# Layer norm, Fourier-domain binding attention and a three-layer ternary network

A Trainium2 kernel in raw Bass for eight cores, and a series of changes to it. Each change is traced through the code, then its result is given.

Each core normalizes 512-token tiles of `x_extra` and `x_own`. The Gram matrix of the former gives a carry, and for each own tile the PE projects k, v and q in the frequency domain, the vector engine multiplies and scans them in `elementwise`, and the PE transforms the result back. Ternary weights are unpacked meanwhile in 48 units: the vector forms sums in `prepare`, the scalar converts them to fp8 and gpsimd stores them to `w0c`, `w1c` and `w2c`. Three layers then run as seven-product block multiplications, the last units being unpacked while these begin. PSUM results rotate through `singles[n % 4]` under `s_mm` and `s_ev`, input chunks through `xring` under `s_xc` and `s_xn`, and unit buffers in pairs under `s_pd`, `s_pa`, `s_po` and `s_ps`. All ordering between engines and DMA queues is written out as semaphore counts.

## The inputs

The reference program's inputs, by name, type and shape, before any split over the cores:

~~~text
L0_attn_x: float32 [4, 8192, 1024]
L0_attn_Wk: float32 [1024, 1024]
L0_attn_bk: float32 [1024]
L0_attn_Wv: float32 [1024, 1024]
L0_attn_bv: float32 [1024]
L0_attn_Wq: float32 [1024, 1024]
L0_attn_bq: float32 [1024]
L0_ffn_k0: bool [2048, 4096]
L0_ffn_k1: bool [4096, 4096]
L0_ffn_k2: bool [4096, 1024]
L0_ffn_s0: float32 []
L0_ffn_s1: float32 []
L0_ffn_s2: float32 []
~~~

## The kernel

This version passes the check below. Parts that the changes do not touch are left out, as marked.

~~~python
import math
import numpy as np
import ml_dtypes
from contextlib import ExitStack
import concourse.bass as bass
import concourse.mybir as mybir
from concourse.bass_utils import run_bass_kernel_spmd
from concourse.alu_op_type import AluOpType as OP
F32 = mybir.dt.float32
BF16 = mybir.dt.bfloat16
U8 = mybir.dt.uint8
U16 = mybir.dt.uint16
F16 = mybir.dt.float16
F8 = mybir.dt.float8e4
AF = mybir.ActivationFunctionType
BF = ml_dtypes.bfloat16
D = 1024
NB = 512
NMB = 4
NDK = 8
TST = 512
NTC = 4
NST = 8
TC = NST * TST
# ... lines 25 to 28 left out
PROJ = ("kR", "kI", "vR", "vI", "qR", "qI")
N_LN = 2 * NST
def ln_own(t):
    return t + NST
X_WIDE = (NST + 1) * NTC
def x_slot(c):
    return c % 10 if c < X_WIDE else (c - X_WIDE) % 6
def x_before(c):
    same = [e for e in range(c) if x_slot(e) == x_slot(c)]
    return len(same), same[-1] if same else None
N_FOLD = 12
W_BUF = (0, 1, 2, 3, 4, 0, 1, 2, 3, 4, 2, 3)
def w_before(n):
    same = [m for m in range(n) if W_BUF[m] == W_BUF[n]]
    return len(same), same[-1] if same else None
CH_BCOL = 32
CH_BROW = 33
CH_SCOL = 53
CH_CARRY = 54
CH_OWN = 55
CH_END = CH_OWN + 24 * NST
def ch_fold(n):
    return 4 * n + (5 if n >= 8 else 0)
def ch_own(t, i):
    return CH_OWN + 24 * t + i
def cols(mb, ri):
    at = mb // 2 * 512 + ri * 256 + mb % 2 * 128
    return slice(at, at + 128)
GRAM_A = ((0, 0, 512, 0, 0), (0, 512, 1024, 0, 512),
          (1, 128, 640, 1, 0), (1, 640, 1024, 1, 512), (7, 896, 1024, 1, 896),
          (2, 256, 768, 3, 0), (2, 768, 1024, 3, 512), (6, 768, 1024, 3, 768))
GRAM_B = ((4, 512, 1024, 2, 0), (3, 384, 896, 2, 512))
GRAM_C = ((3, 896, 1024, 0, 0), (5, 640, 1024, 0, 128))
LOWER = (((7, 0, 0), (6, 1, 0), (2, 1, 768)), ((5, 0, 0), (3, 0, 640), (4, 1, 0), (1, 1, 512)))
GSCALE = 2.0 ** -8
ORDER = ("P1", "P2", "P6", "P5", "P7", "P4", "P3")
BANK = {"P1": 0, "P6": 0, "P7": 0, "P4": 0, "P2": 1, "P5": 2, "P3": 2}
OPENS = ("P1", "P2", "P5")
LAYERS = [(0, 0), (1, 0)]
for _t in range(1, NST):
    LAYERS += [(0, _t), (2, _t - 1), (1, _t)]
LAYERS += [(2, NST - 1)]
PAIRS = (4, 4, 1)
CHUNKS = (28, 56, 14)
# ... lines 73 to 79 left out
N_STEP, N_QUAD, N_CHUNK = _s, _q, _c
RING = 6
C1 = 2.0 ** -8
def step_of(layer, t, pair, prod, q):
    return STEP0[(layer, t)] + 14 * pair + 2 * ORDER.index(prod) + q
def layer_end(layer, t):
    return STEP0[(layer, t)] + 14 * PAIRS[layer]
def c21_before(quad):
    n = [0, 0]
    for lay in LAYERS:
        k = min(max(quad - QUAD0[lay], 0), 2 * PAIRS[lay[0]])
        n[lay[0] == 2] += k
    return n
PROD_AT = {"P1": 0, "P2": 1, "P4": 2, "P7": 3, "P5": 4, "P3": 5, "P6": 6}
def chunk_used(n):
    lay = max((x for x in LAYERS if CHUNK0[x] <= n), key=lambda x: CHUNK0[x])
    i = n - CHUNK0[lay]
    if lay[0] == 0:
        return STEP0[lay] + 2 * i + 2
    if lay[0] == 1:
        return STEP0[lay] + i + 1
    return STEP0[lay] + 2 * (i // 2) + 2
UNITS = ([(0, mh, m) for mh in range(4) for m in range(2)]
         + [(1, mi, kq) for mi in range(8) for kq in range(4)]
         + [(2, kh, k) for kh in range(2) for k in range(4)])
HALF0 = [2 * u if u < 8 else u + 8 for u in range(len(UNITS) + 1)]
N_TERN, FIRST_UNITS = 8, 6
OWN_UNITS, _u = {}, FIRST_UNITS
for _t in range(1, NST):
    _n = 5 if 2 <= _t <= 3 else 4
    OWN_UNITS[_t] = range(_u, _u + _n)
    _u += _n
_places = [(0, 0, 3, 3)] + [(1, 0, p, i) for p in range(4) for i in (0, 1, 3)]
SUM_SPOTS = {p: _u + i for i, p in enumerate(_places[:-1])}
SPOTS = {p: _u + i for i, p in enumerate(_places[1:])}
assert _u + len(SPOTS) == len(UNITS)
TERN = (0, 0, 0, 1, 0, 1, 0, 1)
TERN_BEFORE = [max((x for x in range(u) if TERN[x] == TERN[u]), default=-1) for u in range(N_TERN)]
LATE = ((), (0,), (1,), (2, 3))
def host_consts():
    e = np.arange(512)[:, None].astype(np.float64)
    trig = np.zeros((2, 512, 512))
    G = np.zeros((NMB, 2, 128, 512))
    c = 1.0 / (D * np.sqrt(D))
    for eo in range(2):
        m = 2.0 * np.arange(256)[None, :] + eo
        trig[eo, :, :256] = np.cos(2 * np.pi * e * m / D)
        trig[eo, :, 256:] = -np.sin(2 * np.pi * e * m / D)
        g = np.stack([2 * c * np.cos(2 * np.pi * e * m / D).T, -2 * c * np.sin(2 * np.pi * e * m / D).T])
        if eo == 0:
            trig[0, :, 256] = (-1.0) ** np.arange(512)
# ... lines 131 to 136 left out
def build_nc():
    nc = bass.Bass("TRN2", target_bir_lowering=False)
    x_own = nc.dram_tensor("x_own", [TC, D], F32, kind="ExternalInput")
    x_extra = nc.dram_tensor("x_extra", [TC, D], F32, kind="ExternalInput")
    Wmat = nc.dram_tensor("Wmat", [N_FOLD, 128, NDK * 256], F32, kind="ExternalInput")
    bvec = nc.dram_tensor("bvec", [128, 3 * NDK], F32, kind="ExternalInput")
    kraw = nc.dram_tensor("kraw", [HALF0[-1], 128, 4 * 1024], U8, kind="ExternalInput")
    s0r = nc.dram_tensor("s0r", [128, 1], F32, kind="ExternalInput")
    s1r = nc.dram_tensor("s1r", [128, 1], F32, kind="ExternalInput")
    s2r = nc.dram_tensor("s2r", [128, 1], F32, kind="ExternalInput")
    maskr = nc.dram_tensor("maskr", [128, 1], F32, kind="ExternalInput")
    trigm = nc.dram_tensor("trigm", [D, 512], BF16, kind="ExternalInput")
    Gm = nc.dram_tensor("Gm", [D, 512], BF16, kind="ExternalInput")
    identm = nc.dram_tensor("identm", [128, 128], BF16, kind="ExternalInput")
    xn_dram = nc.dram_tensor("xn_dram", [TC, D], F16, kind="Internal")
    xnt_dram = nc.dram_tensor("xnt_dram", [NST, 128, NDK * TST], F16, kind="Internal")
    partial_dram = nc.dram_tensor("partial_dram", [TC, D], BF16, kind="Internal")
    w0c = nc.dram_tensor("w0c", [4, 7, 128, 2 * 4 * 256], F8, kind="Internal")
    w1c = nc.dram_tensor("w1c", [8, 7, 128, 16 * 256], F8, kind="Internal")
    w2c = nc.dram_tensor("w2c", [7, 2, 128, 8 * 512], F8, kind="Internal")
    out = nc.dram_tensor("out", [TC, D], F32, kind="ExternalOutput")
    es = ExitStack()
    def sem(name):
        return es.enter_context(nc.semaphore(name))
    def sb(name, shape, dt):
        return es.enter_context(nc.sbuf_tensor(name, shape, dt))
# ... lines 163 to 208 left out
    s_lv = sem("s_lv")
    s_prod = sem("s_prod")
    s_xav = sem("s_xav")
    s_tern = sem("s_tern")
# ... lines 213 to 240 left out
    pd = [es.enter_context(nc.psum_tensor(f"pd{i}", [128, 1024], F32))
# ... lines 242 to 245 left out
    def layout(part, *specs):
        made, pos = {}, 0
        with ExitStack() as stack:
            for at, name, shape, dt, size in specs:
                if at * 1024 > pos:
                    stack.enter_context(nc.sbuf_tensor(f"gap_{part}_{at}", [128, at * 1024 - pos], U8))
                made[name] = stack.enter_context(nc.sbuf_tensor(name, shape, dt))
                pos = (at + size) * 1024
        return made
# ... lines 255 to 326 left out
    def own_block(t):
        return xn_t if t else lb["xn_t0"]
    def layer_scale(layer):
        return (s_scales[:, 8:9], s_scales[:, 4:5], 1.0)[layer]
    def gram_done(eng):
        eng.wait_ge(s_gram, 7)
    def load_x(eng, c):
        L, j = c // NTC, c % NTC
        src, t = (x_extra, L) if L < NST else (x_own, L - NST)
        row = t * TST + j * 128
        if x_before(c)[0]:
            eng.wait_ge(s_xn, x_before(c)[1] + 1)
        if X_WIDE <= c < X_WIDE + 6:
            eng.wait_ge(s_wsd, 1 + max(n for n in range(N_FOLD) if W_BUF[n] == 2 + x_slot(c) // 2))
        eng.dma_start(xring[x_slot(c)][:], src.ap()[row:row + 128, :]).then_inc(s_xc[x_slot(c)], 16)
    def units_stored(eng, upto):
        for i in range(2):
            eng.wait_ge(s_po[i], 16 * ((upto + 1 - i) // 2))
            eng.wait_ge(s_ps[i], 16 * ((upto + 1 - i) // 2))
    @block.sync
    def _(sync):
        def write_own(t):
            sync.wait_ge(s_xn, 4 * (ln_own(t) + 1))
            sync.dma_start(
                xn_dram.ap()[t * TST:(t + 1) * TST, :].rearrange("(j p) d -> p j d", p=128),
                own_block(t)[:]).then_inc(s_xnw, 16)
# ... lines 353 to 364 left out
        def store_transposed(t):
            sync.wait_ge(s_xnt[t % 2], 16 * 8 * (t // 2 + 1))
            sync.dma_start(xnt_dram.ap()[t], xn_f[t % 2][:]).then_inc(s_xts[t % 2], 16)
        def load_w(n):
            if w_before(n)[0]:
                sync.wait_ge(s_wsd, w_before(n)[1] + 1)
            elif W_BUF[n] >= 2:
                sync.wait_ge(s_xn, X_WIDE if W_BUF[n] > 2 else NST * NTC)
            sync.dma_start(wtmp[W_BUF[n]][:], Wmat.ap()[n]).then_inc(s_w[W_BUF[n]], 16)
        for c in range(24):
# ... lines 375 to 430 left out
    def _(te):
        def free_bank(n):
            if n >= 4:
                te.wait_ge(s_ev, n - 3)
            return singles[n % 4]
        def gram_blocks(group, tb):
            xb = xn_x[:, tb * D:(tb + 1) * D]
            for g, (i, lo, hi, pair, at) in enumerate(group):
                mm = te.matmul(pd[pair][:, at:at + hi - lo], xb[:, i * 128:(i + 1) * 128], xb[:, lo:hi],
                               start=(tb == 0 and at % 512 == 0), stop=(tb == 31), skip_group_check=True)
                if tb == 31 and (g + 1 == len(group) or group[g + 1][3] != pair):
                    mm.then_inc(s_gram, 1)
# ... lines 443 to 487 left out
        def token_sums():
            te.wait_ge(s_xsh, 1)
            te.wait_ge(s_gv, 2)
            for h in range(2):
                at = pd[0][0:1, 512:1024] if h == 0 else pd[1][0:1, 0:512]
                te.matmul(at, one_t[:, 0:1], xsum_h[:, h * 512:(h + 1) * 512],
                          start=True, stop=True).then_inc(s_gram, 1)
        def lower_rows(rnd):
            for x in range(2):
                for j, pair, at in LOWER[rnd]:
                    if pair == x:
                        for i in range(j):
                            mm = te.matmul(pd[pair][:, at + i * 128: at + (i + 1) * 128],
                                           gram[:, i * D + j * 128: i * D + (j + 1) * 128],
                                           ident_t[:], start=True, stop=True)
                mm.then_inc(s_low, 1)
# ... lines 504 to 528 left out
        def project(t, i):
            p, ri = PROJ[i % 6]
            cs = cols(i // 6, "RI".index(ri))
            bank = free_bank(ch_own(t, i))
            for dk in range(NDK):
                mm = te.matmul(bank, sA[p][:, dk * D + cs.start: dk * D + cs.stop],
                               xn_f[t % 2][:, dk * TST:(dk + 1) * TST], start=(dk == 0), stop=(dk == NDK - 1))
            mm.then_inc(s_mm, 1)
        def carry_sums():
            acc = free_bank(CH_CARRY)
            def reduce(i):
                te.wait_ge(s_prod, i + 1)
                rows = slice(0, 128 if i < NDK else 1)
                for mb in range(NMB):
# ... lines 543 to 552 left out
            for i in range(NDK + 1):
                if i >= 2:
                    te.wait_ge(s_xav, i - 1)
                rows = slice(0, 128 if i < NDK else 1)
                for eo in range(2):
# ... lines 558 to 567 left out
            reduce(NDK)
        def inverse(t, tci):
            q = 4 * t + tci
            te.wait_ge(s_z, NMB * (t + 1))
# ... lines 572 to 578 left out
            for eo in range(2):
                for x in range(4):
                    mb, ri = 2 * eo + x // 2, x % 2
                    at = mb * D + ri * 512 + tci * 128
                    mm = te.matmul(pair[:, eo * 512:(eo + 1) * 512], z_t[t % 2][:, at:at + 128],
                                   sG[:, (2 * mb + ri) * 512:(2 * mb + ri + 1) * 512],
# ... lines 585 to 588 left out
        for t in range(NST):
            te.wait_ge(s_xnt[t % 2], 16 * 8 * (t // 2 + 1))
            for i in range(24):
                project(t, i)
                if t >= 1 and i in (17, 21):
                    for tci in range(2):
                        inverse(t - 1, tci + (2 if i == 21 else 0))
        for layer, t in LAYERS:
            if layer == 0:
# ... lines 598 to 602 left out
            for pair in range(PAIRS[layer]):
                for ip, prod_ in enumerate(ORDER):
                    for q in range(2):
                        quad = QUAD0[(layer, t)] + 2 * pair + q
                        bank = banks[BANK[prod_]][q]
                        if quad < 2 and prod_ in ("P1", "P2"):
                            te.wait_ge(s_sq, 4 * (NST - 1))
                        elif quad < 2 and prod_ == "P5":
                            te.wait_ge(s_ev, CH_END)
                        elif prod_ == "P1":
# ... lines 613 to 630 left out
                        if layer == 2:
                            for kt in range(16):
# ... lines 633 to 635 left out
                                mm = te.matmul(
                                    bank, r1[prod_][:, kt * 256 + q * 128: kt * 256 + (q + 1) * 128],
                                    ring[n % RING][:, (kt % 8) * 512:(kt % 8 + 1) * 512],
                                    start=(opens and kt == 0), stop=(closes and kt == 15),
                                    skip_group_check=True)
                        else:
# ... lines 642 to 645 left out
                            for mi in range(2):
                                for kt in range(nk):
# ... lines 648 to 655 left out
                                    at = base + kt * 256 + mi * 128
                                    mm = te.matmul(
                                        bank[:, mi * 256:(mi + 1) * 256], ring[n % RING][:, at:at + 128], rhs,
                                        start=(opens and kt == 0 and mi == 0),
                                        stop=(closes and kt == nk - 1 and mi == 1),
                                        skip_group_check=True)
                        mm.then_inc(s_step, 1)
                if (layer, t) == (0, 0):
                    for tci in LATE[pair]:
                        inverse(NST - 1, tci)
    @block.scalar
    def _(sc):
        na = 0
        def own(inst):
            nonlocal na
            inst.then_inc(s_act, 1)
            na += 1
        def normalize(L):
            b = L % 2
            sc.wait_ge(s_var, L + 1)
            own(sc.activation(var[b][:], var[b][:], AF.Ln, bias=cst_t[:, 0:1]))
            sc.wait_ge(s_act, na)
            own(sc.activation(rstd[b][:], var[b][:], AF.Exp, scale=cst_t[:, 1:2]))
            sc.wait_ge(s_act, na)
            for j in range(NTC):
                own(sc.activation(shift[b][:, j:j + 1], nmean[b][:, j:j + 1], AF.Copy,
                                  scale=rstd[b][:, j:j + 1]))
            sc.wait_ge(s_act, na)
            if L < NST:
                dst = xn_x[:, L * NTC * D:(L + 1) * NTC * D]
            else:
                t = L - NST
                dst = own_block(t)[:]
                if t == 1:
                    gram_done(sc)
                elif t >= 2:
                    sc.wait_ge(s_xnw, 16 * t)
            for j in range(NTC):
                c = NTC * L + j
                sc.activation(dst[:, j * D:(j + 1) * D], xring[x_slot(c)][:], AF.Identity,
                              scale=rstd[b][:, j:j + 1], bias=shift[b][:, j:j + 1]).then_inc(s_xn, 1)
                if c >= X_WIDE + 1 and c + 5 < NTC * N_LN:
                    load_x(sc, c + 5)
        def evict(n, dst, src, **kw):
            sc.wait_ge(s_mm, n + 1)
            sc.activation(dst, src, AF.Identity if kw else AF.Copy, **kw).then_inc(s_ev, 1)
        def convert(dst, src, scale, bias):
            at = 10 + (-4, -3, -1, 1).index(bias)
            return sc.activation(dst, src, AF.Identity, scale=scale, bias=s_scales[:, at:at + 1], saturate=False)
        def prepare_quarters(u):
            sc.wait_ge(s_tern, u + 1)
            if u >= 2:
                sc.wait_ge(s_po[u % 2], 16 * (u // 2))
            t = tern[TERN[u]]
            convert(w8q[u % 2][:, 0:2048], t[:, 0:2048], 1.0, -1)
            convert(w8q[u % 2][:, 2048:3072], t[:, 2048:3072], -1.0, 1).then_inc(s_pa0, 1)
        def prepare(u):
            scale = 2.0 if UNITS[u][0] else 1.0
            sc.wait_ge(s_pd, u + 1)
            if u >= 2:
                sc.wait_ge(s_ps[u % 2], 16 * (u // 2))
            convert(w8s[u % 2][:, 0:3072], sums[u % 2][:, 0:3072], scale, -4)
            convert(w8s[u % 2][:, 3072:4096], sums[u % 2][:, 3072:4096], scale, -3).then_inc(s_pa, 1)
        def gram_rows(done, i, lo, hi, pair, at):
            sc.wait_ge(s_gram, done)
            sc.activation(gram[:, i * D + lo:i * D + hi], pd[pair][:, at:at + hi - lo], AF.Copy,
                          scale=GSCALE).then_inc(s_ga, 1)
        def lower_row(rnd, j, at):
            sc.wait_ge(s_low, 2 * rnd + 1)
            sc.copy(gram[:, j * D:j * D + j * 128], pd[0][:, at:at + j * 128]).then_inc(s_la, 1)
        def evict_fold(n):
            for i in range(4):
                dm, eo = 2 * (n % 4) + i // 2, i % 2
                at = dm * D + eo * 512
                ch = ch_fold(n) + i
                evict(ch, sA["kvq"[n // 4]][:, at:at + 512], singles[ch % 4])
        sc.wait_ge(s_init, 1)
        for L in range(NST):
            normalize(L)
        gram_rows(1, 0, 0, 1024, 0, 0)
        gram_rows(3, 2, 256, 1024, 3, 0)
        gram_rows(3, 6, 768, 1024, 3, 768)
        gram_rows(4, 4, 512, 1024, 2, 0)
        normalize(ln_own(0))
        sc.wait_ge(s_xs, 32)
        sc.copy(xsum_h[:], xsum[:]).then_inc(s_xsh, 1)
        for n in range(4):
            evict_fold(n)
        for h, bank in enumerate((pd[0][0:1, 512:1024], pd[1][0:1, 0:512])):
            sc.wait_ge(s_gram, 6 + h)
            sc.activation(srow[0:1, h * 512:(h + 1) * 512], bank, AF.Copy, scale=GSCALE).then_inc(s_srow, 1)
        for n in range(4, 8):
            evict_fold(n)
        evict(CH_BCOL, bcol[:], singles[CH_BCOL % 4][:, 0:24])
        gram_done(sc)
        for b, p in enumerate("kv"):
            for eo in range(2):
                n = CH_BROW + 2 * b + eo
                evict(n, brow[p][0:1, eo * 512:(eo + 1) * 512], singles[n % 4][0:1, :])
        lower_row(0, 7, 0)
        evict_fold(8)
        evict_fold(9)
        lower_row(1, 5, 0)
        lower_row(1, 3, 640)
        evict_fold(10)
        prepare_quarters(0)
        evict_fold(11)
        evict(CH_SCOL, scol[:], singles[CH_SCOL % 4][:, 0:NDK])
        prepare(0)
        for i in range(NDK + 1):
            sc.wait_ge(s_q, i + 1)
            if i >= 2:
                sc.wait_ge(s_prod, i - 1)
            rows = slice(0, 128 if i < NDK else 1)
            sc.copy(xav[i % 2][rows, :], pd[i % 2][rows, :]).then_inc(s_xav, 1)
            if i in (1, 4):
                prepare_quarters(1 + i // 4)
            if i in (2, 5):
                prepare(1 + i // 4)
            if i == 7:
                normalize(ln_own(1))
        evict(CH_CARRY, red[:], singles[CH_CARRY % 4][:, 0:12])
        def evict_proj(t, i):
            mb, pr = i // 6, i % 6
            if t >= 1 and pr == 0:
                sc.wait_ge(s_z, NMB * (t - 1) + mb + 1)
            c = 3 * (2 * mb + pr % 2) + pr // 2
            n = ch_own(t, i)
            evict(n, proj[mb][:, pr * 512:(pr + 1) * 512], singles[n % 4], bias=bcol[:, c:c + 1], scale=1.0)
        def evict_inverse(t, tci):
            q = 4 * t + tci
            pair = pd[3] if t == NST - 1 else pd[q % 2]
            sc.wait_ge(s_ifft, q + 1)
            if q >= 4:
                sc.wait_ge(s_pw[q % 4], 16 * (q // 4))
            sc.copy(eo_t[q % 4][:], pair[:, :]).then_inc(s_eo, 1)
            if q >= 1:
                sc.wait_ge(s_sq, q)
            sc.activation(squares[:], pair[:, :], AF.Square, accum_out=S_t[:, q:q + 1]).then_inc(s_sq, 1)
        for i in range(24):
            evict_proj(0, i)
            if i in (1, 6, 13):
                prepare_quarters(3 + i // 6)
            if i in (3, 9, 16):
                prepare(3 + i // 8)
            if i == 22:
                normalize(ln_own(2))
        for t in range(1, NST):
            at = dict(zip((3, 9, 14, 17) if t == 1 else (3, 6, 14, 17, 20), OWN_UNITS[t]))
            for i in range(24):
                evict_proj(t, i)
                if t == 1 and i in (1, 6):
                    prepare_quarters(FIRST_UNITS + i // 6)
                if i == 22 and t + 2 < NST:
                    normalize(ln_own(t + 2))
                if i in (17, 21):
                    for tci in range(2):
                        evict_inverse(t - 1, tci + (2 if i == 21 else 0))
                if i in at:
                    prepare(at[i])
        for i in range(2):
            sc.wait_ge(s_xts[i], 16 * (NST // 2))
        for layer, t in LAYERS:
            scale = layer_scale(layer)
            if (layer, t) == (1, 0):
                for c in s_pw:
                    sc.wait_ge(c, 16 * NST)
            for pair in range(PAIRS[layer]):
                quads = [QUAD0[(layer, t)] + 2 * pair + q for q in range(2)]
                for i, (prod_, taken) in enumerate((("P1", s_c11), ("P6", s_c12), ("P7", s_c22))):
                    for q in range(2):
                        sc.wait_ge(s_step, step_of(layer, t, pair, prod_, q) + 1)
                        if quads[q] >= 2:
                            sc.wait_ge(taken, quads[q] - 1)
                        sc.activation(snap[i][q][:], banks[0][q], AF.Copy, scale=scale).then_inc(s_snap, 1)
                    if (layer, t, pair, i) in SPOTS:
                        prepare(SPOTS[(layer, t, pair, i)])
                if layer < 2:
                    r = r0 if layer == 0 else r1
# ... lines 835 to 839 left out
                if (layer, t, pair, 3) in SPOTS:
                    prepare(SPOTS[(layer, t, pair, 3)])
                if (layer, t) == (0, 0):
                    for tci in LATE[pair]:
                        evict_inverse(NST - 1, tci)
            if (layer, t) == (0, 0):
                sc.wait_ge(s_sq, 4 * NST)
# ... lines 847 to 850 left out
    def _(v):
        nv = 0
        def own(inst):
            nonlocal nv
            inst.then_inc(s_dve, 1)
            nv += 1
            return nv
# ... lines 858 to 860 left out
        v.wait_ge(s_dve, nv)
        v.memset(red[:], 0.0).then_inc(s_init, 1)
        def statistics(L):
            b = L % 2
            for j in range(NTC):
                c = NTC * L + j
                v.wait_ge(s_xc[x_slot(c)], 16 * (x_before(c)[0] + 1))
                for h in range(2):
                    own(v.bn_stats(stats[b][:, (2 * j + h) * 6:(2 * j + h + 1) * 6],
                                   xring[x_slot(c)][:, h * 512:(h + 1) * 512]))
            v.wait_ge(s_dve, nv)
            for j in range(NTC):
                own(v.bn_aggr(mv[b][:, 2 * j:2 * j + 2], stats[b][:, 12 * j:12 * (j + 1)]))
            v.wait_ge(s_dve, nv)
            if L >= 2:
                v.wait_ge(s_xn, NTC * (L - 1))
            pairs = mv[b][:].rearrange("p (j r) -> p r j", r=2)
            own(v.tensor_scalar(nmean[b][:], pairs[:, 0], -1.0, None, op0=OP.mult))
            v.wait_ge(s_dve, nv)
            v.tensor_copy(var[b][:], pairs[:, 1]).then_inc(s_var, 1)
        def halves(n):
            w, o = wtmp[W_BUF[n]], wsd[n % 2]
            v.wait_ge(s_w[W_BUF[n]], 16 * (w_before(n)[0] + 1))
            if n >= 2:
                v.wait_ge(s_mm, ch_fold(n - 2) + 4)
            own(v.tensor_add(o[:, 0:1024], w[:, 0:1024], w[:, 1024:2048]))
            v.wait_ge(s_dve, nv)
            v.tensor_sub(o[:, 1024:2048], w[:, 0:1024], w[:, 1024:2048]).then_inc(s_wsd, 1)
        def prepare(u):
            layer, h, i = UNITS[u][0], HALF0[u], u % 2
            if layer == 0:
                for x in (h, h + 1):
                    v.wait_ge(s_pl[x % 2], 16 * (x // 2 + 1))
                if TERN_BEFORE[u] >= 0:
                    v.wait_ge(s_pa0, TERN_BEFORE[u] + 1)
                    v.wait_ge(s_pd, TERN_BEFORE[u] + 1)
                src = tern[TERN[u]][:].bitcast(U16)
                v.scalar_tensor_tensor(src, raw_t[0][:].bitcast(U16), 257.0,
                                       raw_t[1][:].bitcast(U16), op0=OP.add, op1=OP.subtract).then_inc(s_tern, 1)
                v.wait_ge(s_tern, u + 1)
            else:
                v.wait_ge(s_pl[h % 2], 16 * (h // 2 + 1))
                src = raw_t[h % 2][:].bitcast(U16)
                q = w8q[i][:].bitcast(U16)
                v.wait_ge(s_po[i], 16 * (u // 2))
                own(v.tensor_scalar(q[:, 0:1024], src[:, 0:1024], -128.0, float(0xB8B8), op0=OP.mult, op1=OP.add))
                v.wait_ge(s_dve, nv)
                v.tensor_scalar(q[:, 1024:1536], src[:, 1024:1536], 128.0, float(0x3838),
                                op0=OP.mult, op1=OP.add).then_inc(s_pq, 1)
            f = 1.0 if layer else 2.0
            a11, a12, a22, a21 = (src[:, x * 512:(x + 1) * 512] for x in range(4))
            o7, o1, o4, o2 = (sums[i][:].bitcast(U16)[:, x * 512:(x + 1) * 512] for x in range(4))
            if u == 0:
                v.wait_ge(s_xnw, 16)
            if u >= 2:
                v.wait_ge(s_pa, u - 1)
            own(v.scalar_tensor_tensor(o1, a21, f * 0x0101, a22, op0=OP.add, op1=OP.add))
            own(v.scalar_tensor_tensor(o7, a11, f * 0x0202, a21, op0=OP.add, op1=OP.subtract))
            v.wait_ge(s_dve, nv)
            own(v.tensor_sub(o2, o1, a11))
            v.wait_ge(s_dve, nv)
            v.scalar_tensor_tensor(o4, a12, f * 0x0303, o2, op0=OP.add, op1=OP.subtract).then_inc(s_pd, 1)
        def gram_rows(done, i, lo, hi, pair, at):
            v.wait_ge(s_gram, done)
            v.tensor_scalar(gram[:, i * D + lo:i * D + hi], pd[pair][:, at:at + hi - lo], GSCALE, None,
                            op0=OP.mult).then_inc(s_gv, 1)
        def lower_row(rnd, j, at):
            v.wait_ge(s_low, 2 * rnd + 2)
            v.tensor_copy(gram[:, j * D:j * D + j * 128], pd[1][:, at:at + j * 128]).then_inc(s_lv, 1)
        for L in range(NST):
            statistics(L)
# ... lines 932 to 934 left out
        halves(1)
        statistics(ln_own(0))
        gram_rows(4, 3, 384, 896, 2, 512)
        gram_rows(5, 3, 896, 1024, 0, 0)
# ... lines 939 to 942 left out
        for i, val in enumerate((-4.0, -3.0, -1.0, 1.0)):
            own(v.memset(s_scales[:, 10 + i:11 + i], val))
        own(v.tensor_scalar(s_scales[:, 3:4], s_scales[:, 3:4], 1.0 / GSCALE, None, op0=OP.mult))
        v.wait_ge(s_dve, nv)
        for at in (7, 8):
# ... lines 948 to 952 left out
        own(v.tensor_mul(s_scales[:, 1:2], s_scales[:, 1:2], s_scales[:, 7:8]))
        v.wait_ge(s_dve, nv)
        own(v.tensor_mul(s_scales[:, 0:1], s_scales[:, 0:1], s_scales[:, 1:2]))
        v.wait_ge(s_dve, nv)
        own(v.tensor_mul(s_scales[:, 15:16], s_scales[:, 0:1], s_scales[:, 2:3]))
        v.wait_ge(s_bias, 16)
        b3 = braw[:].rearrange("p (b k) -> p b k", b=3)
        o3 = bsd[:].rearrange("p (e b k) -> p e b k", e=2, b=3)
        own(v.tensor_add(o3[:, 0], b3[:, :, 0:4], b3[:, :, 4:8]))
        v.wait_ge(s_dve, nv)
        v.tensor_sub(o3[:, 1], b3[:, :, 0:4], b3[:, :, 4:8]).then_inc(s_bsd, 1)
        for n in range(2, 10):
            halves(n)
        lower_row(0, 6, 0)
        lower_row(0, 2, 768)
        halves(10)
        halves(11)
        gram_done(v)
        own(v.memset(t16[:], TC * GSCALE))
        prepare(0)
        lower_row(1, 4, 0)
        lower_row(1, 1, 512)
        def products(i):
            rows = slice(0, 128 if i < NDK else 1)
            a = sA["k"][:, i * D:(i + 1) * D] if i < NDK else brow["k"][0:1, :]
            o = prod[i % 2]
            v.wait_ge(s_xav, i + 1)
            if i >= 2:
                v.wait_ge(s_red, i - 1)
            a4 = a.rearrange("p (e h c) -> p e h c", e=2, h=2)
            q4 = xav[i % 2][rows, :].rearrange("p (e h c) -> p e h c", e=2, h=2)
            o4 = o[rows, D:2 * D].rearrange("p (e h c) -> p e h c", e=2, h=2)
            own(v.tensor_mul(o[rows, 0:D], a, xav[i % 2][rows, :]))
            own(v.tensor_mul(o4[:, :, 0], a4[:, :, 1], q4[:, :, 0]))
            v.wait_ge(s_dve, nv)
            v.tensor_mul(o4[:, :, 1], a4[:, :, 0], q4[:, :, 1]).then_inc(s_prod, 1)
        for i in range(NDK + 1):
            products(i)
            if i in (0, 3):
                prepare(1 + i // 3)
            if i == 5:
                statistics(ln_own(1))
        v.wait_ge(s_ev, CH_CARRY + 1)
        own(v.tensor_copy(carry[:, 4:8], red[:, 4:8]))
        v.wait_ge(s_dve, nv)
        own(v.tensor_sub(red[:, 4:8], red[:, 0:4], red[:, 4:8]))
        own(v.tensor_copy(red[0:1, 8:9], carry[0:1, 4:5]))
        v.wait_ge(s_dve, nv)
        own(v.tensor_copy(red[0:1, 4:5], red[0:1, 0:1]))
        v.wait_ge(s_dve, nv)
        carry2 = carry[:].rearrange("p (m r) -> p r m", r=2)
        own(v.tensor_scalar(carry2[:, 0], red[:, 4:8], s_scales[:, 3:4], None, op0=OP.mult))
        own(v.tensor_scalar(carry2[:, 1], red[:, 8:12], s_scales[:, 3:4], None, op0=OP.mult))
        REAL, IMAG = slice(0, 512), slice(512, 1024)
        ROW0 = slice(0, 1)
        def elementwise(t, mb):
            k, kv, q = (proj[mb][:, i * D:(i + 1) * D] for i in range(3))
            x = mb % 2
            u, y, w = u_t[x], y_t[x], kv_t[x]
            z = z_t[t % 2][:, mb * D:(mb + 1) * D]
            v.wait_ge(s_ev, ch_own(t, 6 * mb + 5) + 1)
            v.wait_ge(s_dve, nv)
            own(v.tensor_mul(u[:], k, kv))
            own(v.tensor_mul(y[:, REAL], k[:, REAL], kv[:, IMAG]))
            own(v.tensor_mul(y[:, IMAG], k[:, IMAG], kv[:, REAL]))
            v.wait_ge(s_dve, nv)
            if mb == 0:
                own(v.tensor_copy(y[ROW0, REAL], u[ROW0, IMAG]))
                own(v.memset(y[ROW0, IMAG], 0.0))
                v.wait_ge(s_dve, nv)
                own(v.memset(u[ROW0, IMAG], 0.0))
                v.wait_ge(s_dve, nv)
            for h, (x, op, part) in enumerate(((u, OP.subtract, REAL), (y, OP.add, IMAG))):
                own(v.tensor_tensor_scan(w[:, part], x[:, REAL], x[:, IMAG],
                                         carry[:, 2 * mb + h:2 * mb + h + 1], op0=OP.add, op1=op))
            v.wait_ge(s_dve, nv)
            own(v.tensor_copy(carry[:, 2 * mb:2 * mb + 2], w[:].rearrange("p (r c) -> p c r", r=2)[:, 511]))
            a1 = own(v.tensor_mul(u[:], w[:], q))
            own(v.tensor_mul(y[:, REAL], w[:, IMAG], q[:, REAL]))
            a3 = own(v.tensor_mul(y[:, IMAG], w[:, REAL], q[:, IMAG]))
            if t >= 2:
                v.wait_ge(s_ifft, 4 * (t - 1))
            v.wait_ge(s_dve, a1)
            own(v.tensor_add(z[:, REAL], u[:, REAL], u[:, IMAG]))
            v.wait_ge(s_dve, a3)
            zs = v.tensor_sub(z[:, IMAG], y[:, REAL], y[:, IMAG])
            if mb == 0:
                own(zs)
                v.wait_ge(s_dve, nv)
                zs = v.tensor_copy(z[ROW0, :], u[ROW0, :])
            zs.then_inc(s_z, 1)
        def sums_of_xn(t):
# ... lines 1045 to 1051 left out
            own(v.tensor_sub(o["P6"], x4[:, 1, 1], x4[:, 0, 1]))
            v.wait_ge(s_dve, nv)
            own(v.tensor_sub(o["P7"], o["P6"], x4[:, 0, 0]))
            v.wait_ge(s_dve, nv)
            v.tensor_sub(o["P4"], o["P6"], x4[:, 1, 0]).then_inc(s_xnc, 1)
        prepare(3)
        prepare(4)
        elementwise(0, 0)
        prepare(5)
        elementwise(0, 1)
        statistics(ln_own(2))
        elementwise(0, 2)
        for u in OWN_UNITS[1][:2]:
            prepare(u)
        elementwise(0, 3)
        for t in range(1, NST):
            units = list(OWN_UNITS[t])
            elementwise(t, 0)
            for u in units[2:4]:
                prepare(u)
            elementwise(t, 1)
            for u in units[4:]:
                prepare(u)
            if t + 2 < NST:
                statistics(ln_own(t + 2))
            if t == NST - 1:
                v.wait_ge(s_pa0, N_TERN)
                sums_of_xn(0)
            elementwise(t, 2)
            if t + 1 < NST:
                for u in OWN_UNITS[t + 1][:2]:
                    prepare(u)
            elementwise(t, 3)
        for i in range(2):
            v.wait_ge(s_xts[i], 16 * (NST // 2))
        inv, ninv = inv_t[:, 0:4 * NST], inv_t[:, 4 * NST:8 * NST]
        for layer, t in LAYERS:
            scale = layer_scale(layer)
            if (layer, t) == (1, 0):
                for c in s_pw:
                    v.wait_ge(c, 16 * NST)
# ... lines 1093 to 1112 left out
            for pair in range(PAIRS[layer]):
                quads = [QUAD0[(layer, t)] + 2 * pair + q for q in range(2)]
                if layer == 2:
                    cs = s_scales[:, 15:16]
                    v.wait_ge(s_dve, nv)
                    for name, si, bk, prod_, done, xi, part in (
                            ("C11", 0, 1, "P2", s_c11, 0, slice(0, 512)),
                            ("C22", 2, 2, "P5", s_c22, 2, slice(512, 1024)),
                            ("C21", None, 0, "P4", s_c21v, 0, slice(512, 1024)),
                            ("C12", 1, 2, "P3", s_c12, 2, slice(0, 512))):
                        for q in range(2):
                            o = xa[xi + q][:, part]
# ... lines 1125 to 1134 left out
                r = r0 if layer == 0 else r1
                at = [slice((2 * pair + q) * 512, (2 * pair + q + 1) * 512) for q in range(2)]
                b11, b21, b22 = ([r[p][:, at[q]] for q in range(2)] for p in ("P1", "P2", "P3"))
                for i, (si, bk, prod_, done, dst) in enumerate((
# ... lines 1139 to 1148 left out
                    if (layer, t, pair, i) in SUM_SPOTS:
                        prepare(SUM_SPOTS[(layer, t, pair, i)])
                v.wait_ge(s_dve, nv)
                for q in range(2):
# ... lines 1153 to 1162 left out
                if (layer, t, pair, 3) in SUM_SPOTS:
                    prepare(SUM_SPOTS[(layer, t, pair, 3)])
                if layer == 1 and pair == 1 and t + 1 < NST:
                    sums_of_xn(t + 1)
    @block.gpsimd
    def _(g):
# ... lines 1169 to 1179 left out
        def load_raw(u):
# ... lines 1181 to 1186 left out
            for h in range(HALF0[u], HALF0[u + 1]):
                g.dma_start(raw_t[h % 2][:], kraw.ap()[h]).then_inc(s_pl[h % 2], 16)
        def store_unit(u):
            layer, a, b = UNITS[u]
            c = w0c.ap()[a] if layer == 0 else w1c.ap()[a] if layer == 1 else w2c.ap()[:, a]
            dst = c.rearrange("r p k -> p r k")[:, :, b * 1024:(b + 1) * 1024]
            if layer == 0:
                load_raw(u + 1)
                if u == N_TERN - 1:
                    load_raw(u + 2)
                g.wait_ge(s_pa0, u + 1)
            else:
                g.wait_ge(s_pq, u + 1 - N_TERN)
            g.dma_start(dst[:, 0:3], w8q[u % 2][:].rearrange("p (r k) -> p r k", r=3)).then_inc(s_po[u % 2], 16)
            if layer and u + 2 < len(UNITS):
                load_raw(u + 2)
            g.wait_ge(s_pa, u + 1)
            g.dma_start(dst[:, 3:7], w8s[u % 2][:].rearrange("p (r k) -> p r k", r=4)).then_inc(s_ps[u % 2], 16)
        def store_inverse(t, tci):
            q = 4 * t + tci
            g.wait_ge(s_eo, q + 1)
            g.dma_start(partial_dram.ap()[q * 128:(q + 1) * 128, :], eo_t[q % 4][:]).then_inc(s_pw[q % 4], 16)
        load_raw(0)
        for u in range(FIRST_UNITS):
            store_unit(u)
        for t in range(1, NST):
            units = list(OWN_UNITS[t])
            if t == NST - 1:
                g.wait_ge(s_xnw, 16 * NST)
                g.wait_ge(s_xts[0], 16)
                g.dma_start(xn_b[:], xnt_dram.ap()[0]).then_inc(s_xl, 16)
            for u in units[:3]:
                store_unit(u)
            for tci in range(2):
                store_inverse(t - 1, tci)
            for u in units[3:]:
                store_unit(u)
            for tci in range(2, 4):
                store_inverse(t - 1, tci)
        for tci in range(4):
            store_inverse(NST - 1, tci)
        def load_tile(t):
            for i in range(4):
                rows = slice(t * TST + i * 128, t * TST + (i + 1) * 128)
                if t >= 1:
                    g.wait_ge(s_ow[i], 16 * t)
                g.dma_start(xa[i][:], x_own.ap()[rows, :]).then_inc(s_bx[i], 16)
                g.dma_start(part_b[i][:], partial_dram.ap()[rows, :]).then_inc(s_pr[i], 16)
        for layer, t in LAYERS:
            for pair in range(PAIRS[layer]):
                for i in range(4):
                    if (layer, t, pair, i) in SPOTS:
                        store_unit(SPOTS[(layer, t, pair, i)])
            if layer == 0 and t + 1 < NST:
                g.wait_ge(s_step, layer_end(0, t))
                g.dma_start(xn_b[:], xnt_dram.ap()[t + 1]).then_inc(s_xl, 16)
# ... lines 1243 to 1248 left out
            if layer == 2:
                last = QUAD0[(2, t)] + 2
                for i in range(4):
                    rows = slice(t * TST + i * 128, t * TST + (i + 1) * 128)
                    g.wait_ge(s_c11 if i < 2 else s_c22, last)
                    if i < 2:
                        g.wait_ge(s_c21v, 2 * (t + 1))
                    else:
                        g.wait_ge(s_c12, last)
                    g.dma_start(out.ap()[rows, :], xa[i][:]).then_inc(s_ow[i], 16)
                if t + 1 < NST:
                    load_tile(t + 1)
    es.close()
    return nc
def kernel(L0_attn_x, L0_attn_Wk, L0_attn_bk, L0_attn_Wv, L0_attn_bv,
# ... lines 1264 to 1266 left out
    B, S, _ = x.shape
# ... lines 1268 to 1281 left out
    def rep(v):
        return np.ascontiguousarray(
            np.broadcast_to(np.asarray(v, np.float32).reshape(1, 1), (128, 1)))
# ... lines 1285 to 1292 left out
    for c in range(8):
        b, h = c // 2, c % 2
        im = dict(common)
        im["x_own"] = np.ascontiguousarray(x[b, h * TC:(h + 1) * TC])
        im["x_extra"] = np.ascontiguousarray(x[b, 0:TC])
        im["maskr"] = np.ascontiguousarray(
            np.full((128, 1), 1.0 if h == 1 else 0.0, np.float32))
# ... lines 1300 to 1303 left out
    for c in range(8):
        b, h = c // 2, c % 2
        outp[b, h * TC:(h + 1) * TC] = res.results[c]["out"]
    return outp
~~~

## The check

Each version is built for the chip and then run in the instruction-level simulator with its race detector on. The run must end, and the outputs must be finite and agree with the reference within bounds. A version can fail by a data race (a PSUM bank conflict among them), a semaphore race, a deadlock, NaN or inf, wrong values, a read of memory that it has not written, or a refusal by the build. The simulator fills memory that was never written with NaN and refuses most reads of bytes that still belong to an earlier tile.

## Change 1, to the kernel above

~~~diff
--- before.py
+++ after.py
@@ -1215,13 +1215,9 @@
                 g.wait_ge(s_xnw, 16 * NST)
                 g.wait_ge(s_xts[0], 16)
                 g.dma_start(xn_b[:], xnt_dram.ap()[0]).then_inc(s_xl, 16)
-            for u in units[:3]:
+            for u in units:
                 store_unit(u)
-            for tci in range(2):
-                store_inverse(t - 1, tci)
-            for u in units[3:]:
-                store_unit(u)
-            for tci in range(2, 4):
+            for tci in range(4):
                 store_inverse(t - 1, tci)
         for tci in range(4):
             store_inverse(NST - 1, tci)
~~~

On the gpsimd queue, each tile now stores all its units first and then all four inverse blocks, instead of interleaving them. Two things are to be checked: whether the scalar engine reaches `prepare` for every unit of tile t without a store of tile t's inverse blocks, and whether the `s_pw` counts awaited in `evict_inverse` come only from stores queued ahead of those units.

The scalar calls `prepare` for the fourth unit of tile t at `i == 17` and for a fifth at `i == 20`. That function waits for `s_pd`, raised by the vector, and for `s_ps[u % 2]` at `16 * (u // 2)`, raised by `store_unit(u - 2)`. The vector's `prepare` in turn waits for `s_pl`, `s_pa` and, by layer, `s_po` or `s_pa0`, all belonging to units. None of these is an `s_pw` count, so each `s_pa` that `store_unit` awaits can rise before the iteration's four `store_inverse` calls.

Ahead of the fourth unit stand `evict_inverse(t - 1, 0)` and `evict_inverse(t - 1, 1)`. With q = 4(t - 1) + tci they wait for `s_pw[tci]` at 16(t - 1). Each block adds 16 to its own semaphore, so the last store needed is `store_inverse(t - 2, tci)`. That call closes gpsimd iteration t - 1, ahead of every unit of tile t. At t = 1, q is below 4 and no wait is issued. Blocks 2 and 3 at `i == 21` follow the same count. Each `eo_t[q % 4]` therefore keeps its block until stored, and no circle forms.

Verdict: it passes the check.

Result: the version passed the check.

## Change 2, on top of change 1

This one passes the check and is taken as given; later changes start from it.

~~~diff
--- before.py
+++ after.py
@@ -106,10 +106,10 @@
 N_TERN, FIRST_UNITS = 8, 6
 OWN_UNITS, _u = {}, FIRST_UNITS
 for _t in range(1, NST):
-    _n = 5 if 2 <= _t <= 3 else 4
+    _n = 4 if _t <= 3 else 3
     OWN_UNITS[_t] = range(_u, _u + _n)
     _u += _n
-_places = [(0, 0, 3, 3)] + [(1, 0, p, i) for p in range(4) for i in (0, 1, 3)]
+_places = [(0, 0, p, 3) for p in (1, 2, 3)] + [(1, 0, p, i) for p in range(4) for i in range(4)]
 SUM_SPOTS = {p: _u + i for i, p in enumerate(_places[:-1])}
 SPOTS = {p: _u + i for i, p in enumerate(_places[1:])}
 assert _u + len(SPOTS) == len(UNITS)
@@ -671,6 +671,9 @@
             inst.then_inc(s_act, 1)
             na += 1
         def normalize(L):
+            norm_factors(L)
+            norm_blocks(L, range(NTC))
+        def norm_factors(L):
             b = L % 2
             sc.wait_ge(s_var, L + 1)
             own(sc.activation(var[b][:], var[b][:], AF.Ln, bias=cst_t[:, 0:1]))
@@ -681,6 +684,8 @@
                 own(sc.activation(shift[b][:, j:j + 1], nmean[b][:, j:j + 1], AF.Copy,
                                   scale=rstd[b][:, j:j + 1]))
             sc.wait_ge(s_act, na)
+        def norm_blocks(L, blocks):
+            b = L % 2
             if L < NST:
                 dst = xn_x[:, L * NTC * D:(L + 1) * NTC * D]
             else:
@@ -690,7 +695,7 @@
                     gram_done(sc)
                 elif t >= 2:
                     sc.wait_ge(s_xnw, 16 * t)
-            for j in range(NTC):
+            for j in blocks:
                 c = NTC * L + j
                 sc.activation(dst[:, j * D:(j + 1) * D], xring[x_slot(c)][:], AF.Identity,
                               scale=rstd[b][:, j:j + 1], bias=shift[b][:, j:j + 1]).then_inc(s_xn, 1)
@@ -801,13 +806,16 @@
             if i == 22:
                 normalize(ln_own(2))
         for t in range(1, NST):
-            at = dict(zip((3, 9, 14, 17) if t == 1 else (3, 6, 14, 17, 20), OWN_UNITS[t]))
+            at = dict(zip((3, 9, 13, 15) if t == 1 else (2, 5, 13, 15), OWN_UNITS[t]))
             for i in range(24):
                 evict_proj(t, i)
                 if t == 1 and i in (1, 6):
                     prepare_quarters(FIRST_UNITS + i // 6)
-                if i == 22 and t + 2 < NST:
-                    normalize(ln_own(t + 2))
+                if i == 19 and t + 2 < NST:
+                    norm_factors(ln_own(t + 2))
+                    norm_blocks(ln_own(t + 2), (0, 1))
+                if i == 23 and t + 2 < NST:
+                    norm_blocks(ln_own(t + 2), (2, 3))
                 if i in (17, 21):
                     for tci in range(2):
                         evict_inverse(t - 1, tci + (2 if i == 21 else 0))
@@ -1067,11 +1075,9 @@
         for t in range(1, NST):
             units = list(OWN_UNITS[t])
             elementwise(t, 0)
-            for u in units[2:4]:
+            for u in units[2:]:
                 prepare(u)
             elementwise(t, 1)
-            for u in units[4:]:
-                prepare(u)
             if t + 2 < NST:
                 statistics(ln_own(t + 2))
             if t == NST - 1:
~~~

## Change 3, on top of change 2

~~~diff
--- before.py
+++ after.py
@@ -695,7 +695,7 @@
                     gram_done(sc)
                 elif t >= 2:
                     sc.wait_ge(s_xnw, 16 * t)
-            for j in blocks:
+            for j in range(NTC):
                 c = NTC * L + j
                 sc.activation(dst[:, j * D:(j + 1) * D], xring[x_slot(c)][:], AF.Identity,
                               scale=rstd[b][:, j:j + 1], bias=shift[b][:, j:j + 1]).then_inc(s_xn, 1)
~~~

The loop in `norm_blocks` now runs over `range(NTC)` instead of over its argument `blocks`. Two things are to be checked: whether `s_xn` rises exactly once per chunk, as the thresholds in `write_own`, `load_x` and `statistics` assume, and whether each `load_x(sc, c + 5)` is issued once, so that `s_xc` counts and `xring` contents match the chunk being read.

At t = 1 the scalar calls `norm_blocks` for L = 11, chunks 44 to 47, first at `i == 19` and again at `i == 23`. With `for j in range(NTC)` each call handles all four chunks. `s_xn` is 48 after the first call and 52 after the second, so later thresholds no longer name their chunks.

In the first call chunk 45 issues `load_x(sc, 50)`. Slots are (44 - 36) % 6 = 2 and (50 - 36) % 6 = 2. The load's wait, `s_xn >= 45`, is met by the first pass over chunk 44, and its DMA will take `s_xc[2]` from 96 to 112. The second call opens with j = 0 and reads `xring[2]` for chunk 44 again. What stands behind it is `s_var >= 12`, for which `statistics(11)` waited on `s_xc[2]` at 16 × 6 = 96.

Nothing ahead of that read waits for 112. The Trainium skill's DMA page makes the full completion count the only sign that data has landed, so the read races with the write of chunk 50. The surplus `s_xn` counts begin with this activation's own increment, and the second loads come after it.

Verdict: it fails with a data race.

Result: the version failed with a data race.

~~~text
RaceCondition: Single-core race (core 0)
READ(xring2) without proper synchronization with prior op WRITE(xring2) that updates s_xc2 to 112, but this READ only waited on s_xc2 >= 96. The prior op is SDMA packets on HWDGE queue of Activation (qActDynamicHW) engines 0,1,2,3,4,5,6,7,8,9,10,11,12,13,14,15 (#8 on engine 0).
Prior Instruction I-27524 : ACT DMACopy out=[dt.float32@xring2_set:[[1024, 128], [1, 1024]]] in=[dt.float32@x_own_set+2359296:[[1024, 128], [1, 1024]]] queue=qActDynamicHW mode=Copy oob_is_err=True cce_op=AluOpType.bypass single_packet=False ant_dge_precooked=True  update:S[s_xc2]+=16
[cut]
~~~

## Change 4, on top of change 2

~~~diff
--- before.py
+++ after.py
@@ -771,15 +771,13 @@
             sc.wait_ge(s_q, i + 1)
             if i >= 2:
                 sc.wait_ge(s_prod, i - 1)
-            rows = slice(0, 128 if i < NDK else 1)
-            sc.copy(xav[i % 2][rows, :], pd[i % 2][rows, :]).then_inc(s_xav, 1)
+            sc.copy(xav[i % 2][:], pd[i % 2][:, :]).then_inc(s_xav, 1)
             if i in (1, 4):
                 prepare_quarters(1 + i // 4)
             if i in (2, 5):
                 prepare(1 + i // 4)
-            if i == 7:
+            if i == 6:
                 normalize(ln_own(1))
-        evict(CH_CARRY, red[:], singles[CH_CARRY % 4][:, 0:12])
         def evict_proj(t, i):
             mb, pr = i // 6, i % 6
             if t >= 1 and pr == 0:
@@ -797,9 +795,13 @@
             if q >= 1:
                 sc.wait_ge(s_sq, q)
             sc.activation(squares[:], pair[:, :], AF.Square, accum_out=S_t[:, q:q + 1]).then_inc(s_sq, 1)
-        for i in range(24):
+        sc.wait_ge(s_prod, NDK - 1)
+        for i in range(2):
             evict_proj(0, i)
-            if i in (1, 6, 13):
+        evict(CH_CARRY, red[:], singles[CH_CARRY % 4][:, 0:12])
+        for i in range(2, 24):
+            evict_proj(0, i)
+            if i in (2, 6, 13):
                 prepare_quarters(3 + i // 6)
             if i in (3, 9, 16):
                 prepare(3 + i // 8)
~~~

The change copies all rows into `xav` every time, normalizes one step earlier, evicts two projections before `CH_CARRY` and delays one `prepare_quarters`. Two things are to be checked: whether `s_ev` reaching `CH_CARRY + 1` means `red` is written before the vector engine reads it, and whether the `s_ev` count in `free_bank` keeps `project(0, 3)` off `singles[CH_CARRY % 4]` until its eviction.

Channels 0 to 53 have been evicted when the projections begin, so `s_ev` is 54. The scalar then evicts channels 55 and 56 through `evict_proj(0, 0)` and `evict_proj(0, 1)`, and only afterwards channel 54, `CH_CARRY`. `evict_proj(0, 0)` alone makes the count 55, which is `CH_CARRY + 1`. The vector passes `v.wait_ge(s_ev, CH_CARRY + 1)` and can copy from `red` the zeros of its early memset. Those bytes are written, so this first fault does not stop at the read.

`project(0, 3)` is channel 58, and 58 % 4 and 54 % 4 are both 2: it takes the bank holding the carry sums. `free_bank(58)` waits for `s_ev >= 55`, also supplied by `evict_proj(0, 0)`. The PE may then write while the scalar reads `singles[2]` for `CH_CARRY`. The scalar is ordered only up to `s_mm >= 57`; `project(0, 3)` makes it 59.

The Trainium skill's PSUM page states that such a write and read in one bank and quadrant collide without arbitration. That eviction reads its bank before writing `red`, so the collision is met there.

Verdict: it fails with a data race.

Result: the version failed with a data race.

~~~text
PsumBankConflict: PSUM bank conflict (core 0): Activation READ(pd3) and the earlier PE WRITE(pd3) both use PSUM bank 6, partitions 0-31, and nothing orders them: the earlier instruction is PE instruction #1000 and engine Activation is only synchronized with PE instructions through #984. Two engines may not access one 2048-byte PSUM bank within the same 32-partition quadrant at the same time, reads included and whether or not their bytes overlap (here partitions 0-127 on PE and 0-127 on Activation): the bank is one single-ported RAM per partition and the hardware does not arbitrate. On trn2 the NEFF runs to completion and NRT reports TRAINIUM_NC_ERROR_TYPE_PSUM_COLLISION (NRT_EXEC_COMPLETED_WITH_ERR, code 1004), a colliding read can return corrupted data and a colliding Activation or DVE write is mostly dropped; measured for every pairing of a PE write, an Activation read or write and a DVE read or write in one block, clean across quadrants and across banks. Order the two with a semaphore wait, or put them on different banks. (neuron-cc's scheduler fences such pairs, in a pass concourse does not run; Tile serializes the accesses to each PSUM bank.)
[cut]
~~~
